# A change to a kernel

A Trainium2 kernel in Tile for eight cores. Each change is traced through the code before it is run; then its result is given, and at the end why.

## The reference

~~~python
import numpy as np
import jax
import jax.numpy as jnp
def _softmax(x, axis=-1):
    return jax.nn.softmax(x, axis=axis)
def _gelu(x):
    return jax.nn.gelu(x, approximate=True)
def _silu(x):
    return jax.nn.silu(x)
def _sigmoid(x):
    return jax.nn.sigmoid(x)
def _layernorm(x, axis=-1, eps=1e-05):
    m = jnp.mean(x, axis=axis, keepdims=True)
    v = jnp.var(x, axis=axis, keepdims=True)
    return (x - m) / jnp.sqrt(v + eps)
def _scatter_add(tgt, idx, src, axis=0):
    return tgt.at[idx].add(src)
def _segment_sum(src, seg, n):
    return jax.ops.segment_sum(src, seg, n)
kernel_name = 'mk_adaln_d1_jaxref_r4_bd6188'
def setup_float32(seed: int=0):
    np.random.seed(seed)
    _w = jnp.asarray
    def _L0_attn_setup():
        import jax, jax.numpy as jnp
        import numpy as np
        D_MODEL = 256
        N_HEADS = 16
        SEQ_LEN = 512
        BATCH = 4
        D_HEAD = D_MODEL // N_HEADS
        key = jax.random.key(0)
        ks = jax.random.split(key, 5)
        s = 1.0 / np.sqrt(D_MODEL)
        x = jax.random.normal(ks[0], (BATCH, SEQ_LEN, D_MODEL), dtype=jnp.float32)
        W_qkv = jax.random.uniform(ks[1], (3 * D_MODEL, D_MODEL), jnp.float32, -s, s)
        b_qkv = jax.random.uniform(ks[2], (3 * D_MODEL,), jnp.float32, -s, s)
        W_o = jax.random.uniform(ks[3], (D_MODEL, D_MODEL), jnp.float32, -s, s)
        b_o = jax.random.uniform(ks[4], (D_MODEL,), jnp.float32, -s, s)
        return {'x': x, 'W_qkv': W_qkv, 'b_qkv': b_qkv, 'W_o': W_o, 'b_o': b_o}
    _L0_attn_in = _L0_attn_setup()
    def _L0_ffn_setup():
        import jax, jax.numpy as jnp
        import numpy as np
        D_MODEL, D_FF, N_EXPERTS, TOP_K = (256, 512, 8, 2)
        B, S = (2, 512)
        key = jax.random.key(0)
        k1, k2, k3, k4 = jax.random.split(key, 4)
        scale = 0.02
        return {'x': jax.random.normal(k1, (B, S, D_MODEL), dtype=jnp.float32), 'gate_w': jax.random.normal(k2, (D_MODEL, N_EXPERTS), dtype=jnp.float32) * scale, 'w1': jax.random.normal(k3, (N_EXPERTS, D_MODEL, D_FF), dtype=jnp.float32) * scale, 'w2': jax.random.normal(k4, (N_EXPERTS, D_FF, D_MODEL), dtype=jnp.float32) * scale}
    _L0_ffn_in = _L0_ffn_setup()
    _L0_c = _w((lambda *s: np.random.randn(*s).astype(np.float32) * 0.05)(4, 256))
    _L0_wmod = _w((lambda *s: np.random.randn(*s).astype(np.float32) * 0.05)(256, 6 * 256) * 256 ** (-0.5))
    _d = {'L0_attn_x': _L0_attn_in['x'], 'L0_attn_W_qkv': _L0_attn_in['W_qkv'], 'L0_attn_b_qkv': _L0_attn_in['b_qkv'], 'L0_attn_W_o': _L0_attn_in['W_o'], 'L0_attn_b_o': _L0_attn_in['b_o'], 'L0_ffn_gate_w': _L0_ffn_in['gate_w'], 'L0_ffn_w1': _L0_ffn_in['w1'], 'L0_ffn_w2': _L0_ffn_in['w2'], 'L0_c': _L0_c, 'L0_wmod': _L0_wmod}
    _x0 = _d['L0_attn_x']
    _d['L0_attn_x'] = jax.random.normal(jax.random.fold_in(jax.random.key(0), 1), (4, 1024, 256), dtype=_x0.dtype)
    del _x0
    return _d
def reference_float32(L0_attn_x, L0_attn_W_qkv, L0_attn_b_qkv, L0_attn_W_o, L0_attn_b_o, L0_ffn_gate_w, L0_ffn_w1, L0_ffn_w2, L0_c, L0_wmod):
    def _L0_attn_ref(x, W_qkv, b_qkv, W_o, b_o):
        import jax, jax.numpy as jnp
        import numpy as np
        D_MODEL = 256
        N_HEADS = 16
        SEQ_LEN = 512
        BATCH = 4
        D_HEAD = D_MODEL // N_HEADS
        b, t, d = x.shape
        qkv = x @ W_qkv.T + b_qkv
        qkv = qkv.reshape(b, t, 3, N_HEADS, D_HEAD)
        Q, K, V = jnp.moveaxis(qkv, 2, 0)
        Q = Q.transpose(0, 2, 1, 3)
        K = K.transpose(0, 2, 1, 3)
        V = V.transpose(0, 2, 1, 3)
        scores = jnp.einsum('bhqd,bhkd->bhqk', Q, K) / np.sqrt(D_HEAD)
        causal = jnp.triu(jnp.full((t, t), -jnp.inf, dtype=scores.dtype), k=1)
        attn = jax.nn.softmax(scores + causal, axis=-1)
        O = jnp.einsum('bhqk,bhkd->bhqd', attn, V)
        O = O.transpose(0, 2, 1, 3).reshape(b, t, d)
        return O @ W_o.T + b_o
    def _L0_ffn_ref(x, gate_w, w1, w2):
        import jax, jax.numpy as jnp
        import numpy as np
        D_MODEL, D_FF, N_EXPERTS, TOP_K = (256, 512, 8, 2)
        B, S = (2, 512)
        router_logits = jnp.einsum('bsd,de->bse', x, gate_w)
        top_logits, top_idx = jax.lax.top_k(router_logits, TOP_K)
        top_w = jax.nn.softmax(top_logits, axis=-1)
        combine = jnp.sum(jax.nn.one_hot(top_idx, N_EXPERTS, dtype=x.dtype) * top_w[..., None], axis=-2)
        h = jax.nn.silu(jnp.einsum('bsd,edf->ebsf', x, w1))
        y = jnp.einsum('ebsf,efd->ebsd', h, w2)
        out = jnp.einsum('ebsd,bse->bsd', y, combine)
        return out
    x = L0_attn_x
    mod = (_silu(L0_c) @ L0_wmod).reshape(L0_c.shape[0], 6, 1, -1)
    sa, ca, ga, sb, cb, gb = (mod[:, 0], mod[:, 1], mod[:, 2], mod[:, 3], mod[:, 4], mod[:, 5])
    ga = (2 * (ga >= 0) - 1) * jnp.maximum(jnp.abs(ga), 0.25)
    gb = (2 * (gb >= 0) - 1) * jnp.maximum(jnp.abs(gb), 0.25)
    h = _layernorm(x, axis=-1) * (1 + ca) + sa
    x = x + ga * _L0_attn_ref(h, L0_attn_W_qkv, L0_attn_b_qkv, L0_attn_W_o, L0_attn_b_o)
    h = _layernorm(x, axis=-1) * (1 + cb) + sb
    x = x + gb * _L0_ffn_ref(h, L0_ffn_gate_w, L0_ffn_w1, L0_ffn_w2)
    return x
_drawn_inputs = setup_float32
def setup_float32(seed=0):
    import zlib
    import numpy as np
    out = dict(_drawn_inputs(seed))
    spreads = {}
    factors = {'L0_attn_W_qkv': 7.467,
     'L0_attn_b_qkv': 8.0,
     'L0_attn_W_o': 5.903,
     'L0_attn_b_o': 21.513,
     'L0_ffn_gate_w': 4.912,
     'L0_ffn_w1': 4.274,
     'L0_ffn_w2': 4.233,
     'L0_c': 3.062,
     'L0_wmod': 3.011}
    for name, (base, spread) in spreads.items():
        noise = np.random.default_rng([zlib.crc32(name.encode()), seed]).standard_normal(out[name].shape)
        drawn = base * np.exp(spread * noise) if base else spread * noise
        out[name] = jnp.asarray(drawn.astype(out[name].dtype))
    for name, factor in factors.items():
        out[name] = (out[name] * factor).astype(out[name].dtype)
    return out
def setup_inputs():
    return {k: jnp.asarray(v).astype(jnp.bfloat16) for k, v in setup_float32(0).items()}
def reference(**inputs):
    out = reference_float32(**{k: v.astype(jnp.float32) for k, v in inputs.items()})
    return jax.tree.map(lambda v: v.astype(jnp.bfloat16), out)
~~~

## The kernel

This version passes the check below.

~~~python
from contextlib import ExitStack
import ml_dtypes
import numpy as np
from concourse import bass, mybir
FP = mybir.dt.float32
BF = mybir.dt.bfloat16
HF = mybir.dt.float16
ALU = mybir.AluOpType
ACTF = mybir.ActivationFunctionType
AX = mybir.AxisListType
NEG = -1e30
ORDER = (1, 3, 2, 0)
RANKS = {}
MANUAL = set()
def input_shard_spec():
    return {
        "L0_attn_x": (("core_a", "core_b"), None, None),
        "L0_c": (("core_a", "core_b"), None),
    }
def _tables():
    bf = ml_dtypes.bfloat16
    ident = np.eye(128, dtype=np.float32)
    c = np.arange(64)
    tri = np.where(c[:, None] <= c[None, :], 0.0, NEG).astype(np.float32)
    mask = np.zeros((128, 64), np.float32)
    mask[:64] = tri
    maskq = np.zeros((128, 2, 64), np.float32)
    maskq[:64, 0] = tri.T
    maskq[64:, 1] = tri.T
    ktab = np.zeros((128, 1024), np.float32)
    qtab = np.zeros((2, 128, 512), np.float32)
    ki, kr = np.arange(1024) // 128, (np.arange(1024) % 128) // 64
    qi = np.arange(512) // 64
    for a in range(4):
        for i in range(8):
            ktab[32 * a + 17 + i] = np.where((ki == i) & (kr == 1), 1024.0, 0.0)
            for p in range(2):
                qtab[p, 32 * a + 17 + i] = np.where((i > qi) | ((i == qi) & (p == 0)), -57344.0, 0.0)
            if i:
                ktab[32 * a + 24 + i] = np.where((ki == i) & (kr == 0), 1024.0, 0.0)
                qtab[:, 32 * a + 24 + i] = np.where(i > qi, -57344.0, 0.0)
    perm = np.zeros((2, 128, 128), np.float32)
    for p in range(2):
        for n in range(128):
            perm[p, (n % 64) + 64 * (p if n < 64 else 1 - p), n] = 1.0
    ktab[0] = 1.0
    qtab[:, 0] = 1.0
    qtab[:, 1:] *= 0.25
    idq = np.zeros((128, 2, 4, 128), np.float32)
    idq[:] = ident[:, None, None, :]
    idq[0] = 0.0
    idq[0, 1, :, 16::32] = 1.0
    return [t.astype(bf) for t in (ident, mask, maskq, ktab, qtab, idq)] + [ident.astype(np.float16), perm.astype(np.float16), ident]
class Plan:
    def __init__(self, slots, ranks):
        self.tasks = []
        self.ranks = ranks
        self.names = []
        self.free = dict(slots)
    def add(self, eng, dur, fn, deps=(), prio=5.0, acq=None, rel=None, lat=0.0, kind=None, grp=None, name=None):
        self.names.append(name)
        self.tasks.append((eng, dur, fn, tuple(d for d in deps if d is not None), self.ranks.get(name, prio), acq, rel, lat, kind, grp))
        return len(self.tasks) - 1
    def run(self, emit=True):
        SEM, SWITCH = 0.15, 1.3
        n = len(self.tasks)
        free = dict(self.free)
        end = [None] * n
        engines = sorted({t[0] for t in self.tasks})
        busy = {e: 0.0 for e in engines}
        todo = {e: sorted((i for i in range(n) if self.tasks[i][0] == e), key=lambda i: (self.tasks[i][4], i)) for e in engines}
        releases = []
        order = []
        table, hold, ups, otile = "E", None, None, None
        silus, nups = {}, {}
        t = 0.0
        while any(todo.values()):
            for r in [r for r in releases if r[0] <= t + 1e-9]:
                free[r[1]] += 1
                releases.remove(r)
            moved = False
            for e in engines:
                if busy[e] > t + 1e-9:
                    continue
                for i in todo[e]:
                    _, dur, _, deps, _, acq, rel, lat, kind, grp = self.tasks[i]
                    if any(end[d] is None or end[d] + (SEM if self.tasks[d][0] != e else 0.05) > t + 1e-9 for d in deps):
                        continue
                    if acq == "o" and otile == grp:
                        acq = None
                    if acq is not None and free[acq] <= 0:
                        continue
                    if kind == "S" and hold not in (None, grp) or kind == "E" and hold is not None:
                        continue
                    if kind == "up" and ups not in (None, grp) or kind == "score" and ups is not None:
                        continue
                    if kind in ("E", "S") and table != kind:
                        dur += SWITCH
                        table = kind
                    if kind == "S":
                        silus[grp] = silus.get(grp, 0) + 1
                        hold = grp if silus[grp] < 4 else None
                    if kind == "up":
                        nups[grp] = nups.get(grp, 0) + 1
                        ups = grp if nups[grp] < 4 else None
                    if acq is not None:
                        free[acq] -= 1
                        if acq == "o":
                            otile = grp
                    busy[e] = t + dur
                    end[i] = t + dur + lat
                    if rel is not None:
                        releases.append((t + dur + SEM, rel))
                    todo[e].remove(i)
                    order.append(i)
                    moved = True
                    break
            if not moved:
                nxt = [b for b in busy.values() if b > t + 1e-9] + [r[0] for r in releases if r[0] > t + 1e-9]
                nxt += [x + d for x in end if x is not None for d in (0.05, SEM) if x + d > t + 1e-9]
                assert nxt, "plan is stuck"
                t = min(nxt)
        if emit:
            for i in order:
                self.tasks[i][2]()
        return max(end), order, end
def kernel(tc, ins, outs):
    nc = tc.nc
    out = outs[0]
    x = ins["L0_attn_x"]
    c = ins["L0_c"]
    wqkv = ins["L0_attn_W_qkv"]
    bqkv = ins["L0_attn_b_qkv"]
    wo = ins["L0_attn_W_o"]
    bo = ins["L0_attn_b_o"]
    gw = ins["L0_ffn_gate_w"]
    w1 = ins["L0_ffn_w1"]
    w2 = ins["L0_ffn_w2"]
    wmod = ins["L0_wmod"]
    names = ("tid", "tmask", "tmaskq", "tktab", "tqtab", "tidq", "tidh", "tperm", "tidf")
    t_id, t_mask, t_maskq, t_ktab, t_qtab, t_idq, t_idh, t_perm, t_idf = [nc.inline_tensor(a, name=n) for a, n in zip(_tables(), names)]
    with ExitStack() as st:
        cp = st.enter_context(tc.sbuf_pool(name="const", bufs=1))
        wk = st.enter_context(tc.sbuf_pool(name="work", bufs=4))
        ps_s = st.enter_context(tc.psum_pool(name="ps_s", bufs=2))
        ps_o = st.enter_context(tc.psum_pool(name="ps_o", bufs=1))
        ps_m = st.enter_context(tc.psum_pool(name="ps_m", bufs=2))
        ps_c = st.enter_context(tc.psum_pool(name="ps_c", bufs=1))
        def bank(name, shape=(128, 512), dt=FP):
            return ps_m.tile(list(shape), dt, name=name, tag="m")
        def chain(name, shape=(128, 512), dt=FP):
            return ps_c.tile(list(shape), dt, name=name, tag="c")
        def big(name, shape=(128, 2, 512), dt=FP):
            return ps_s.tile(list(shape), dt, name=name, tag="s")
        xn = cp.tile([128, 8, 256], BF, name="xn")
        xv = x[0].rearrange("(t p) d -> p t d", p=128)
        wmods = cp.tile([128, 2, 1536], BF, name="wmods")
        wmv = wmod.rearrange("(k p) n -> p k n", p=128)
        wqn = cp.tile([128, 6, 256], BF, name="wqn")
        crow = cp.tile([1, 256], BF, name="crow")
        identb = cp.tile([128, 128], BF, name="identb")
        idq = cp.tile([128, 2, 4, 128], BF, name="idq")
        brow = cp.tile([1, 1024], BF, name="brow")
        permh = cp.tile([128, 128], HF, name="permh")
        qtab = cp.tile([128, 512], BF, name="qtab")
        ktab = cp.tile([128, 1024], BF, name="ktab")
        maskb = cp.tile([128, 64], BF, name="maskb")
        maskq = cp.tile([128, 2, 64], BF, name="maskq")
        identh = cp.tile([128, 128], HF, name="identh")
        won = cp.tile([128, 2, 256], BF, name="won")
        identf = cp.tile([128, 128], FP, name="identf")
        gwb = cp.tile([128, 2, 8], BF, name="gwb")
        xo = cp.tile([128, 4, 256], BF, name="xo")
        zer = cp.tile([128, 512], BF, name="zer")
        ones = cp.tile([1, 128], BF, name="ones")
        neghalf = cp.tile([128, 8], FP, name="neghalf")
        wT = cp.tile([128, 2, 2, 16, 32], BF, name="wT")
        wvT = cp.tile([128, 2, 256], BF, name="wvT")
        vv = cp.tile([128, 8, 16, 17], HF, name="vv")
        QTz = cp.tile([128, 4, 4, 4, 128], HF, name="QTz")
        def manual(engines=None):
            return tc.manual_schedule() if engines is None else tc.manual_schedule(engines=engines)
        pro = ExitStack()
        pro.enter_context(manual())
        nc.sync.dma_start(out=crow[:], in_=c[:, :])
        nc.scalar.dma_start(out=xn[:, 0:4, :], in_=xv[:, 0:4, :])
        nc.scalar.dma_start(out=wqn[:], in_=wqkv.rearrange("(o p) d -> p o d", p=128))
        nc.sync.dma_start(out=identb[:], in_=t_id[:, :])
        par = nc.sync.partition_id() % 2
        nc.scalar.dma_start(out=wmods[:, :, 0:512], in_=wmv[:, :, 0:512])
        nc.scalar.dma_start(out=xn[:, 4:8, :], in_=xv[:, 4:8, :])
        nc.sync.dma_start(out=permh[:], in_=t_perm[bass.ds(par, 1), :, :].rearrange("o p c -> (o p) c"))
        nc.sync.dma_start(out=brow[:, 0:768], in_=bqkv[:].unsqueeze(0))
        nc.sync.dma_start(out=idq[:], in_=t_idq[:, :, :, :])
        nc.sync.dma_start(out=ktab[:], in_=t_ktab[:, :])
        nc.sync.dma_start(out=qtab[:], in_=t_qtab[bass.ds(par, 1), :, :].rearrange("o p c -> (o p) c"))
        nc.sync.dma_start(out=maskq[:], in_=t_maskq[:, :, :])
        nc.sync.dma_start(out=identh[:], in_=t_idh[:, :])
        nc.sync.dma_start(out=maskb[:], in_=t_mask[:, :])
        nc.sync.dma_start(out=wmods[:, :, 512:1536], in_=wmv[:, :, 512:1536])
        nc.sync.dma_start(out=won[:], in_=wo.rearrange("(o p) d -> p o d", p=128))
        nc.sync.dma_start(out=brow[:, 768:1024], in_=bo[:].unsqueeze(0))
        nc.sync.dma_start(out=identf[:], in_=t_idf[:, :])
        nc.sync.dma_start(out=gwb[:], in_=gw.rearrange("(k p) n -> p k n", p=128))
        xov = x[0].rearrange("(j s r c) d -> r s c j d", j=4, s=2, r=2, c=64)[bass.ds(par, 1)]
        for h in range(2):
            nc.sync.dma_start(out=xo[64 * h:64 * h + 64, :, :], in_=xov[:, h].rearrange("o c j d -> (o c) j d"))
        w1s = cp.tile([128, 8, 2, 512], BF, name="w1s")
        w2s = cp.tile([128, 8, 4, 256], BF, name="w2s")
        def load_experts():
            for e in range(8):
                nc.sync.dma_start(out=w1s[:, e], in_=w1[e].rearrange("(k p) n -> p k n", p=128))
                nc.sync.dma_start(out=w2s[:, e], in_=w2[e].rearrange("(k p) n -> p k n", p=128))
        nc.vector.memset(zer[:], 0.0)
        nc.vector.memset(ones[:], 1.0)
        nc.vector.memset(QTz[:, :, 0:2, :, :], 0.0)
        nc.gpsimd.memset(neghalf[:], -0.5)
        nc.gpsimd.memset(wT[:], 0.0)
        junk = chain("junk")
        def warm(n, w=512):
            for _ in range(n):
                nc.tensor.matmul(junk[:, 0:w], lhsT=zer[:, 0:128], rhs=zer[:, 0:w], start=True, stop=True, skip_group_check=True)
        warm(7)
        cc_ps = bank("cc_ps")
        for k in range(2):
            nc.tensor.matmul(cc_ps[:, k:k + 1], lhsT=crow[:, 128 * k:128 * k + 128], rhs=ones[:, 0:1], start=True, stop=True)
        cth = cp.tile([128, 2], FP, name="cth")
        ccol = cp.tile([128, 2], FP, name="ccol")
        sc = cp.tile([128, 2], BF, name="sc")
        def tanh_c():
            nc.scalar.activation(cth[:], cc_ps[:, 0:2], ACTF.Tanh, scale=0.5)
        def sc_cols():
            nc.vector.tensor_scalar_mul(ccol[:], cc_ps[:, 0:2], 0.5)
            nc.vector.scalar_tensor_tensor(sc[:], cth[:], 1.0, ccol[:], ALU.add, ALU.mult)
        mcol = cp.tile([128, 10], FP, name="mcol")
        def modcols(base, cols, alloc):
            mc_ps = alloc("mc_ps")
            for i, col in enumerate(cols):
                for m in range(2):
                    for k in range(2):
                        nc.tensor.matmul(mc_ps[:, 2 * i + m:2 * i + m + 1], lhsT=wmods[:, k, col + 128 * m:col + 128 * m + 128],
                                         rhs=sc[:, k:k + 1], start=(k == 0), stop=(k == 1))
            nc.vector.tensor_copy(mcol[:, base:base + 4], mc_ps[:, 0:4])
            nc.vector.tensor_scalar_add(mcol[:, base + 2:base + 4], mcol[:, base + 2:base + 4], 1.0)
        wps = big("wps", (128, 2, 8, 128), BF)
        def wtrans():
            for t in (2, 3, 0, 1, 4, 5):
                for k in range(2):
                    nc.tensor.transpose(wps[:, k, t, :], wqn[:, t, 128 * k:128 * k + 128], identb[:])
            nc.scalar.copy(wT[:, :, 1, :, 0:16], wps[:, :, 2:4, :].rearrange("p k t (h d) -> p k (t h) d", d=16))
            nc.scalar.activation(wT[:, :, 0, :, 0:16], wps[:, :, 0:2, :].rearrange("p k t (h d) -> p k (t h) d", d=16), ACTF.Copy, scale=0.25)
            nc.scalar.copy(wvT[:], wps[:, :, 4:6, :].rearrange("p k t c -> p k (t c)"))
        st1 = cp.tile([128, 8, 6], FP, name="st1")
        mv1 = cp.tile([128, 8, 2], FP, name="mv1")
        rs1 = cp.tile([128, 8], FP, name="rs1")
        xh = cp.tile([128, 8, 256], HF, name="xh")
        hT = cp.tile([128, 2, 1024], HF, name="hT")
        hTv = hT[:].rearrange("p k (i r c) -> p k i r c", r=2, i=8)
        KT = cp.tile([128, 4, 1024], HF, name="KT")
        def ln_stats(half):
            for t in range(4 * half, 4 * half + 4):
                nc.vector.bn_stats(st1[:, t, :], xn[:, t, :])
        def ln_rstd(half):
            ts = slice(4 * half, 4 * half + 4)
            for t in range(4 * half, 4 * half + 4):
                nc.vector.bn_aggr(mv1[:, t, :], st1[:, t, :])
            nc.vector.tensor_scalar_add(rs1[:, ts], mv1[:, ts, 1], 1e-5)
            nc.gpsimd.tensor_tensor(rs1[:, ts], rs1[:, ts], neghalf[:, 0:4], ALU.pow)
        def ln_norm(half):
            for t in range(4 * half, 4 * half + 4):
                nc.vector.tensor_scalar(xh[:, t, :], xn[:, t, :], mv1[:, t, 0:1], rs1[:, t:t + 1], ALU.subtract, ALU.mult)
        def hT_mm(half, k, tp2=None):
            tp = bank("tp", (128, 4, 128)) if half == 0 else tp2[:, k]
            for i in range(4):
                nc.tensor.matmul(tp[:, i, :], lhsT=xh[:, 4 * half + i, 128 * k:128 * k + 128], rhs=permh[:], start=True, stop=True, skip_group_check=True)
                if half == 0 and k == 0:
                    warm(1, 256)
            return tp
        def hT_evac(half, k, tp, act):
            dst = hT[:, k, 512 * half:512 * half + 512]
            src = tp.rearrange("p i c -> p (i c)")
            if act:
                nc.scalar.activation(dst, src, ACTF.Identity, scale=mcol[:, 2 + k:3 + k], bias=mcol[:, k:k + 1])
            else:
                nc.vector.tensor_scalar(dst, src, mcol[:, 2 + k:3 + k], mcol[:, k:k + 1], ALU.mult, ALU.add)
        def k_mm(n, gp):
            pp = big("pp")
            for gi in range(2):
                g = 2 * gp + gi
                for k in range(2):
                    nc.tensor.matmul(pp[:, gi, :], lhsT=wT[:, k, 1, 4 * g:4 * g + 4, :].rearrange("p a b -> p (a b)"), rhs=hT[:, k, 512 * n:512 * n + 512], start=(k == 0), stop=False)
                nc.tensor.matmul(pp[:, gi, :], lhsT=idq[:, 1, g, :], rhs=ktab[:, 512 * n:512 * n + 512], start=False, stop=True)
            return pp
        def k_evac(n, gp, pp):
            nc.scalar.copy(KT[:, 2 * gp:2 * gp + 2, 512 * n:512 * n + 512], pp[:])
        def q_mm(n, gp):
            pp = bank("ppq", (128, 2, 256))
            for gi in range(2):
                g = 2 * gp + gi
                for k in range(2):
                    nc.tensor.matmul(pp[:, gi, :], lhsT=wT[:, k, 0, 4 * g:4 * g + 4, :].rearrange("p a b -> p (a b)"), rhs=hTv[:, k, 4 * n:4 * n + 4, 0, :],
                                     start=(k == 0), stop=False, skip_group_check=True)
                nc.tensor.matmul(pp[:, gi, :], lhsT=idq[:, 0, g, :], rhs=qtab[:, 256 * n:256 * n + 256], start=False, stop=True, skip_group_check=True)
            return pp
        def q_evac(n, gp, pp, act):
            for a in range(4):
                rows = slice(32 * a, 32 * a + 32)
                dst = QTz[rows, 2 * gp:2 * gp + 2, 2 * n:2 * n + 2, a, :]
                src = pp[rows].rearrange("p g (j q) -> p g j q", j=2)
                if act:
                    nc.scalar.copy(dst, src)
                else:
                    nc.vector.tensor_copy(dst, src)
        def q_mm4(n):
            pp = big("ppq4", (128, 4, 256))
            for g in range(4):
                for k in range(2):
                    nc.tensor.matmul(pp[:, g, :], lhsT=wT[:, k, 0, 4 * g:4 * g + 4, :].rearrange("p a b -> p (a b)"), rhs=hTv[:, k, 4 * n:4 * n + 4, 0, :],
                                     start=(k == 0), stop=False, skip_group_check=True)
                nc.tensor.matmul(pp[:, g, :], lhsT=idq[:, 0, g, :], rhs=qtab[:, 256 * n:256 * n + 256], start=False, stop=True, skip_group_check=True)
            return pp
        def q_evac4(n, pp):
            for a in range(4):
                rows = slice(32 * a, 32 * a + 32)
                nc.scalar.copy(QTz[rows, :, 2 * n:2 * n + 2, a, :], pp[rows].rearrange("p g (j q) -> p g j q", j=2))
        def v_mm(n):
            pv = big("pv", (128, 4, 256))
            for i in range(4):
                kt = 4 * n + i
                for k in range(2):
                    nc.tensor.matmul(pv[:, i, :], lhsT=hT[:, k, 128 * kt:128 * kt + 128], rhs=wvT[:, k, :], start=(k == 0), stop=(k == 1), skip_group_check=True)
            return pv
        def v_evac(n, pv):
            nc.scalar.copy(vv[:, 4 * n:4 * n + 4, :, 0:16], pv[:].rearrange("p i (h d) -> p i h d", h=16))
        grow = cp.tile([128, 256], FP, name="grow")
        woTg = cp.tile([128, 2, 256], HF, name="woTg")
        xres = cp.tile([128, 4, 256], FP, name="xres")
        gw32 = cp.tile([128, 2, 8], FP, name="gw32")
        gcol = cp.tile([128, 8], FP, name="gcol")
        gsg = cp.tile([128, 4], FP, name="gsg")
        bvh = cp.tile([128, 2], HF, name="bvh")
        wong = cp.tile([128, 2, 256], HF, name="wong")
        gabo = cp.tile([128, 2], FP, name="gabo")
        gbc = cp.tile([128, 4, 128], FP, name="gbc")
        grow1 = cp.tile([128, 256], FP, name="grow1")
        w2g = cp.tile([128, 2, 4, 256], BF, name="w2g")
        L = {}
        def ls_cols():
            L["mc"] = mc = chain("mc2")
            for i, col in enumerate((768, 1024, 512, 1280)):
                for m in range(2):
                    for k in range(2):
                        nc.tensor.matmul(mc[:, 2 * i + m:2 * i + m + 1], lhsT=wmods[:, k, col + 128 * m:col + 128 * m + 128],
                                         rhs=sc[:, k:k + 1], start=(k == 0), stop=(k == 1), skip_group_check=True)
            for i in range(4):
                nc.tensor.matmul(mc[:, 8 + i:9 + i], lhsT=brow[:, 512 + 128 * i:640 + 128 * i], rhs=ones[:, 0:1], start=True, stop=True, skip_group_check=True)
        def ls_clip():
            mc = L["mc"]
            nc.vector.tensor_copy(gcol[:], mc[:, 4:12])
            nc.vector.tensor_copy(mcol[:, 4:8], mc[:, 0:4])
            nc.vector.tensor_scalar(gsg[:], gcol[:, 0:4], 0.0, 2.0, ALU.is_ge, ALU.mult)
            nc.vector.tensor_scalar_add(mcol[:, 6:8], mcol[:, 6:8], 1.0)
            nc.vector.tensor_scalar_add(gsg[:], gsg[:], -1.0)
            nc.vector.tensor_copy(bvh[:], gcol[:, 4:6])
            nc.vector.tensor_mul(gcol[:, 0:4], gcol[:, 0:4], gsg[:])
            nc.vector.scalar_tensor_tensor(gcol[:, 0:4], gcol[:, 0:4], 0.25, gsg[:], ALU.max, ALU.mult)
        def ls_wong():
            for t in range(2):
                nc.scalar.activation(wong[:, t, :], won[:, t, :], ACTF.Copy, scale=gcol[:, t:t + 1])
        def ls_wot():
            L["wo"] = chain("wo_ps", (128, 2, 2, 128), HF)
            for t in range(2):
                for k in range(2):
                    nc.tensor.transpose(L["wo"][:, k, t, :], wong[:, t, 128 * k:128 * k + 128], identh[:])
        def ls_wotg():
            nc.scalar.copy(woTg[:], L["wo"][:].rearrange("p k t c -> p k (t c)"))
        def ls_bo():
            L["bo"] = chain("bo_ps")
            for t in range(2):
                for k in range(2):
                    nc.tensor.matmul(L["bo"][:, t:t + 1], lhsT=woTg[:, k, 128 * t:128 * t + 128], rhs=bvh[:, k:k + 1], start=(k == 0), stop=(k == 1))
        def ls_gabo():
            nc.vector.tensor_mul(gabo[:], gcol[:, 6:8], gcol[:, 0:2])
            nc.vector.tensor_add(gabo[:], gabo[:], L["bo"][:, 0:2])
        def ls_gbc():
            nc.gpsimd.tensor_copy(gbc[:, 0:2, :], gabo[:].unsqueeze(2).to_broadcast([128, 2, 128]))
            nc.gpsimd.tensor_copy(gbc[:, 2:4, :], gcol[:, 2:4].unsqueeze(2).to_broadcast([128, 2, 128]))
        def ls_gr():
            L["gr"] = chain("gr_ps")
            for i in range(4):
                nc.tensor.matmul(L["gr"][:, 128 * i:128 * i + 128], lhsT=gbc[:, i, :], rhs=identf[:], start=True, stop=True, skip_group_check=True)
        def ls_grow():
            nc.scalar.copy(grow1[:], L["gr"][:, 0:256])
            nc.scalar.copy(grow[:], L["gr"][:, 256:512])
        def ls_xres():
            for j in range(4):
                nc.gpsimd.tensor_add(xres[:, j, :], xo[:, j, :], grow1[:])
            nc.gpsimd.tensor_copy(gw32[:], gwb[:])
        outb = [cp.tile([128, 256], BF, name=f"outb{j}") for j in range(4)]
        every = [cp.tile([128, 8, 256], BF, name=f"every{j}") for j in range(4)]
        h2T = cp.tile([128, 2, 512], HF, name="h2T")
        x2s = cp.tile([128, 4, 256], FP, name="x2s")
        cws = cp.tile([128, 4, 8], FP, name="cws")
        accs = cp.tile([128, 4, 256], FP, name="accs")
        nc.scalar.activation(cth[:], zer[:, 0:2], ACTF.Tanh)
        ln_stats(0)
        ln_rstd(0)
        tanh_c()
        sc_cols()
        wtrans()
        modcols(0, (0, 256), bank)
        warm(2, 256)
        ln_norm(0)
        tps = [hT_mm(0, k) for k in range(2)]
        for k in range(2):
            hT_evac(0, k, tps[k][:], k == 0)
        warm(3, 256)
        b16 = idq[0:1].rearrange("o t g (a e) -> o t (g a) e", e=32)
        nc.vector.tensor_scalar_mul(b16[:, 0, :, 0:16], brow[:, 0:256].rearrange("o (h d) -> o h d", d=16), 0.25)
        nc.vector.tensor_copy(b16[:, 1, :, 0:16], brow[:, 256:512].rearrange("o (h d) -> o h d", d=16))
        ln_stats(1)
        ln_rstd(1)
        pp = k_mm(0, 0)
        k_evac(0, 0, pp)
        pp = q_mm(0, 0)
        q_evac(0, 0, pp, False)
        ln_norm(1)
        nc.gpsimd.memset(vv[:, :, :, 16:17], 1.0)
        nc.gpsimd.memset(QTz[:, :, 2:4, :, :], 0.0)
        plan = Plan({"s": 2, "m": 2, "c": 1, "o": 1, "P": 4, "PD": 3, "gg": 4}, RANKS)
        add = plan.add
        B = {}
        ready = {"K0": None, "K1": None}
        def put(key, f):
            def g():
                B[key] = f()
            return g
        add("DVE", 4.5, lambda: None, prio=-10.0)
        c1 = add("CLK", 4.3, lambda: None)
        c2 = add("CLK", 1.0, lambda: None, [c1])
        k0 = add("PE", 1.6, put(("k0",), lambda: k_mm(0, 1)), prio=0.8, acq="s", name="k0p")
        k0 = add("ACT", 0.91, lambda: k_evac(0, 1, B["k0",]), [k0], prio=0.8, rel="s", name="k0e")
        q0 = add("PE", 0.8, put(("q0",), lambda: q_mm(0, 1)), prio=0.8, acq="m", name="q0p")
        q0 = add("ACT", 1.92, lambda: q_evac(0, 1, B["q0",], True), [q0], prio=0.8, rel="m", name="q0e")
        def hT_both():
            tp = big("tp2h", (128, 2, 4, 128))
            for k in range(2):
                hT_mm(1, k, tp)
            return tp
        hm = add("PE", 1.0, put(("hT",), hT_both), [c2], prio=1.0, acq="s", name="hp")
        he = add("ACT", 1.35, lambda: [hT_evac(1, k, B["hT",][:, k], True) for k in range(2)], [hm], prio=1.0, rel="s", name="he")
        def vtask(n, deps, prio):
            m = add("PE", 1.1, put(("v", n), lambda: v_mm(n)), deps, prio=prio, acq="s", name=f"vp{n}")
            return add("ACT", 0.91, lambda: v_evac(n, B["v", n]), [m], prio=prio, rel="s", name=f"ve{n}")
        v0 = vtask(0, [], 1.05)
        kdone = []
        for gp in range(2):
            m = add("PE", 1.6, put(("k", gp), lambda gp=gp: k_mm(1, gp)), [he], prio=1.1, acq="s", name=f"kp{gp}")
            kdone.append(add("ACT", 0.91, lambda gp=gp: k_evac(1, gp, B["k", gp]), [m], prio=1.1, rel="s", name=f"ke{gp}"))
        m = add("PE", 1.6, put(("q",), lambda: q_mm4(1)), [he], prio=1.2, acq="s", name="qp")
        q1 = add("ACT", 3.62, lambda: q_evac4(1, B["q",]), [m], prio=1.2, rel="s", name="qe")
        v1 = vtask(1, [he], 1.3)
        add("SP", 0.5, load_experts, prio=9.0)
        l1 = add("PE", 0.6, ls_cols, prio=1.5, acq="c", name="late")
        l2 = add("DVE", 1.0, ls_clip, [l1], prio=1.5, rel="c", name="late")
        l3 = add("ACT", 0.8, ls_wong, [l2], prio=1.5, name="late")
        l4 = add("PE", 0.4, ls_wot, [l3], prio=1.5, acq="c", name="late")
        l5 = add("ACT", 0.48, ls_wotg, [l4], prio=1.5, rel="c", name="late")
        l6 = add("PE", 0.2, ls_bo, [l5], prio=1.5, acq="c", name="late")
        l7 = add("DVE", 0.3, ls_gabo, [l6], prio=1.5, rel="c", name="late")
        l8 = add("POOL", 0.7, ls_gbc, [l7])
        l9 = add("PE", 1.0, ls_gr, [l8], prio=1.5, acq="c", name="late")
        l10 = add("ACT", 0.6, ls_grow, [l9], prio=1.5, rel="c", name="late")
        lx = add("POOL", 2.7, ls_xres, [l10])
        c3 = add("CLK", 18.0, lambda: None, [c2])
        lw = [add("POOL", 2.4, lambda e=e: nc.gpsimd.tensor_mul(w2g[:, e], w2s[:, 6 + e], grow[:].unsqueeze(1).to_broadcast([128, 4, 256])), [l10, c3], prio=8.0) for e in range(2)]
        def plan_max(j, gp, base):
            nk = 256 * (j + 1)
            cmx = cp.tile([128, 2, 8], FP, name=f"cmx{j}{gp}")
            def mm(key, k0, w, hs):
                M = B[key] = bank("M")
                for i, hl in enumerate(hs):
                    g, a = 2 * gp + hl // 4, hl % 4
                    nc.tensor.matmul(M[:, w * i:w * i + w], lhsT=QTz[:, g, j, a, :], rhs=KT[:, g, k0:k0 + w], start=(i == 0), stop=True, skip_group_check=True)
                if k0 + w == nk:
                    nh = len(hs)
                    d = M[:, 512 - 256 * nh:512].rearrange("p (h t r c) -> p h t r c", h=nh, t=2, r=2)
                    for i in range(nh):
                        nc.tensor.matmul(d[:, i, :, 0, :], lhsT=identb[:], rhs=maskq[:], start=False, stop=True, skip_group_check=True)
            def red(key, k0, hs):
                nc.vector.reduce_max(cmx[:, k0 // 512, hs[0]:hs[0] + len(hs)], B[key][:].rearrange("p (h c) -> p h c", h=len(hs)), axis=AX.X)
            rs = []
            for c0 in range(0, nk, 512):
                w = min(512, nk - c0)
                for hs in ([[h] for h in range(8)] if w == 512 else [[h, h + 1] for h in range(0, 8, 2)]):
                    key = ("M", j, gp, c0, hs[0])
                    deps = [kdone[gp]] if c0 >= 512 else [k0] if gp else []
                    deps.append(q1 if j >= 2 else q0 if gp else c1)
                    m = add("PE", 0.27 + 0.07 * len(hs) * (c0 + w == nk), lambda key=key, c0=c0, w=w, hs=hs: mm(key, c0, w, hs), deps, prio=base, acq="m", name=f"M{j}{gp}")
                    rs.append(add("DVE", 0.6, lambda key=key, c0=c0, hs=hs: red(key, c0, hs), [m], prio=base, rel="m", name=f"R{j}{gp}"))
            def f_c16():
                cm = cmx[:, 0, :]
                if nk > 512:
                    cm2 = wk.tile([128, 8], FP, name="cm2")
                    nc.vector.tensor_max(cm2[:], cmx[:, 0, :], cmx[:, 1, :])
                    cm = cm2[:]
                c16 = B["c16", j, gp] = wk.tile([128, 8], HF, name="c16")
                nc.vector.tensor_scalar_mul(c16[:], cm, -1.0)
            def f_ct():
                ct = B["ct", j, gp] = chain("ct", (4, 2, 128), HF)
                for gi in range(2):
                    nc.tensor.transpose(ct[:, gi, :], B["c16", j, gp][:, 4 * gi:4 * gi + 4], identh[:])
            def f_nm():
                nm = B["nm", j, gp] = wk.tile([4, 2, 128], HF, name="nm")
                nc.vector.tensor_copy(nm[:], B["ct", j, gp][:])
            def f_row(a, eng):
                eng.dma_start(out=QTz[32 * a + 16:32 * a + 17, 2 * gp:2 * gp + 2, j, a, :], in_=B["nm", j, gp][a:a + 1, :, :])
            t1 = add("DVE", 0.35, f_c16, rs, prio=0.3, name=f"fin{j}{gp}")
            t2 = add("PE", 0.25, f_ct, [t1], prio=0.3, acq="c", name=f"fin{j}{gp}")
            t3 = add("DVE", 0.2, f_nm, [t2], prio=0.3, rel="c", name=f"fin{j}{gp}")
            return [add("SP" if a % 2 == 0 else "POOL", 0.55, lambda a=a: f_row(a, nc.sync if a % 2 == 0 else nc.gpsimd), [t3], prio=0.0, lat=2.2) for a in range(4)]
        Os = {}
        PD = [cp.tile([128, 4, 256], HF, name=f"PD{i}") for i in range(3)]
        for t in PD:
            nc.gpsimd.memset(t[:, :, 0:64], 0.0)
        pdn = [0]
        def plan_exp(j, gp, rows, base):
            pvs = []
            for g in (2 * gp, 2 * gp + 1):
                for u in range(j + 1):
                    kts = (2 * j + 1, 2 * j) if u == 0 else (2 * u - 2, 2 * u - 1)
                    key = (j, g, u)
                    def score(key=key, g=g, u=u, kts=kts):
                        S = B["S", key] = big("S")
                        if u == 0:
                            A = S[:, 0, :].rearrange("p (b a c) -> p b a c", b=2, a=4)
                            nc.tensor.matmul(A[:, 0], lhsT=KT[:, g, 128 * kts[0]:128 * kts[0] + 128], rhs=QTz[:, g, j, :, 64:128], start=True, stop=True, skip_group_check=True)
                            for half in range(2):
                                o = A[:, 1] if half == 0 else S[:, 1, 0:256].rearrange("p (a c) -> p a c", a=4)
                                nc.tensor.matmul(o, lhsT=KT[:, g, 128 * kts[1]:128 * kts[1] + 128], rhs=QTz[:, g, j, :, 64 * half:64 * half + 64],
                                                 start=(half == 1), stop=True, skip_group_check=True)
                            nc.tensor.matmul(S[:, 0, :].rearrange("p (b c) -> p b c", c=64), lhsT=identb[:], rhs=maskb[:].unsqueeze(1).to_broadcast([128, 8, 64]),
                                             start=False, stop=True, skip_group_check=True)
                        else:
                            for i, kt in enumerate(kts):
                                nc.tensor.matmul(S[:, i, :], lhsT=KT[:, g, 128 * kt:128 * kt + 128], rhs=QTz[:, g, j, :, :].rearrange("p a q -> p (a q)"),
                                                 start=True, stop=True, skip_group_check=True)
                    def expo(key=key, u=u):
                        S = B["S", key]
                        if u == 0:
                            P = B["P", key] = PD[pdn[0] % 3]
                            pdn[0] += 1
                            nc.scalar.activation(P[:].rearrange("p a (b c) -> p b a c", c=64)[:, 1:4], S[:].rearrange("p i (b a c) -> p (i b) a c", b=2, a=4)[:, 0:3], ACTF.Exp)
                        else:
                            P = B["P", key] = wk.tile([128, 2, 4, 128], HF, name="P")
                            nc.scalar.activation(P[:].rearrange("p i a q -> p i (a q)"), S[:], ACTF.Exp)
                    def pv(key=key, g=g, u=u, kts=kts):
                        first = j not in Os
                        if first:
                            Os[j] = ps_o.tile([128, 16, 17], FP, name="O")
                        P = B["P", key]
                        for i, kt in enumerate(kts):
                            for a in range(4):
                                nc.tensor.matmul(Os[j][:, 4 * g + a, :], lhsT=P[:, a, 128 * i:128 * i + 128] if u == 0 else P[:, i, a, :], rhs=vv[:, kt, 4 * g + a, :],
                                                 start=first, stop=True, skip_group_check=True)
                                first = False
                    t1 = add("PE", 0.53 + 0.13 * (u == 0), score, rows, prio=base + 0.02 * u, acq="s", kind="score", name=f"S{j}{g}")
                    t2 = add("ACT", 0.91 - 0.21 * (u == 0), expo, [t1], prio=base, rel="s", acq="PD" if u == 0 else "P", kind="E", name=f"X{j}{g}")
                    pvs.append(add("PE", 0.21, pv, [t2, v1 if kts[0] >= 4 else v0], prio=base - 0.05, acq="o", rel="PD" if u == 0 else "P", grp=j, name=f"V{j}{g}"))
            return pvs
        def plan_post(j, pvs):
            x2 = x2s[:, j, :]
            cw = cws[:, j, :]
            V = {}
            def w(name, shape, dt=FP):
                V[name] = wk.tile(shape, dt, name=name)
                return V[name]
            def a1():
                nc.vector.reciprocal(w("rl", [128, 16])[:], Os[j][:, :, 16])
                nc.vector.tensor_mul(w("On", [128, 16, 16], HF)[:], Os[j][:, :, 0:16], V["rl"][:].unsqueeze(2).to_broadcast([128, 16, 16]))
            def a2():
                V["ot"] = chain("ot", (128, 2, 128), HF)
                for k in range(2):
                    nc.tensor.transpose(V["ot"][:, k, :], V["On"][:, 8 * k:8 * k + 8, :].rearrange("p h d -> p (h d)"), identh[:])
            def a3():
                nc.vector.tensor_copy(w("oT", [128, 2, 128], HF)[:], V["ot"][:])
            def a4():
                V["ap"] = chain("ap_")
                for k in range(2):
                    nc.tensor.matmul(V["ap"][:, 0:256], lhsT=V["oT"][:, k, :], rhs=woTg[:, k, :], start=(k == 0), stop=(k == 1))
            def a5():
                nc.vector.tensor_add(x2, V["ap"][:, 0:256], xres[:, j, :])
                nc.vector.bn_stats(w("st2", [128, 6])[:], x2)
                nc.vector.bn_aggr(w("mv2", [128, 2])[:], V["st2"][:])
                nc.vector.tensor_scalar_add(w("rs2", [128, 1])[:], V["mv2"][:, 1:2], 1e-5)
            def a6():
                nc.gpsimd.tensor_tensor(V["rs2"][:], V["rs2"][:], neghalf[:, 0:1], ALU.pow)
            def a7():
                nc.vector.tensor_scalar(w("xh2", [128, 256])[:], x2, V["mv2"][:, 0:1], V["rs2"][:], ALU.subtract, ALU.mult)
            def a8():
                V["tp2"] = chain("tp2", (128, 2, 128))
                for k in range(2):
                    nc.tensor.transpose(V["tp2"][:, k, :], V["xh2"][:, 128 * k:128 * k + 128], identf[:])
            def a9():
                w("h2f", [128, 2, 128])
                for k in range(2):
                    nc.vector.tensor_scalar(V["h2f"][:, k, :], V["tp2"][:, k, :], mcol[:, 6 + k:7 + k], mcol[:, 4 + k:5 + k], ALU.mult, ALU.add)
            def b1():
                nc.gpsimd.tensor_copy(h2T[:, :, 128 * j:128 * j + 128], V["h2f"][:])
            def b2():
                V["lg"] = chain("lg")
                for k in range(2):
                    nc.tensor.matmul(V["lg"][:, 0:8], lhsT=V["h2f"][:, k, :], rhs=gw32[:, k, :], start=(k == 0), stop=(k == 1))
            def b3():
                nc.vector.tensor_copy(w("lgs", [128, 8])[:], V["lg"][:, 0:8])
                nc.vector.max(w("m8", [128, 8])[:], V["lgs"][:])
                nc.vector.tensor_scalar_mul(w("nm1", [128, 1])[:], V["m8"][:, 0:1], -1.0)
            def b4():
                nc.scalar.activation(w("ee", [128, 8])[:], V["lgs"][:], ACTF.Exp, bias=V["nm1"][:])
            def b5():
                nc.vector.scalar_tensor_tensor(cw, V["lgs"][:], V["m8"][:, 1:2], V["ee"][:], ALU.is_ge, ALU.mult, accum_out=w("csum", [128, 1])[:])
                nc.vector.reciprocal(V["csum"][:], V["csum"][:])
                nc.vector.tensor_scalar_mul(cw, cw, V["csum"][:])
            t = add("DVE", 0.55, a1, pvs, prio=0.1, rel="o", name=f"post{j}")
            t = add("PE", 0.15, a2, [t], prio=0.1, acq="c", name=f"post{j}")
            t = add("DVE", 0.2, a3, [t], prio=0.1, rel="c", name=f"post{j}")
            t = add("PE", 0.28, a4, [t, l5], prio=0.1, acq="c", name=f"post{j}")
            t = add("DVE", 1.2, a5, [t, lx], prio=0.1, rel="c", name=f"post{j}")
            t = add("POOL", 0.98, a6, [t], prio=-1.0)
            t = add("DVE", 0.28, a7, [t], prio=0.1, name=f"post{j}")
            t = add("PE", 0.55, a8, [t], prio=0.1, acq="c", name=f"post{j}")
            t = add("DVE", 0.66, a9, [t, l2], prio=0.1, rel="c", name=f"post{j}")
            th = add("POOL", 0.34, b1, [t], prio=-1.0)
            t = add("PE", 0.15, b2, [t, lx], prio=0.1, acq="c", name=f"post{j}")
            t = add("DVE", 0.5, b3, [t], prio=0.1, rel="c", name=f"post{j}")
            t = add("ACT", 0.2, b4, [t], prio=0.1, kind="E", name=f"post{j}")
            t = add("DVE", 0.6, b5, [t], prio=0.1, name=f"post{j}")
            return th, t
        def plan_moe(j, th, tc_, base):
            ts = slice(128 * j, 128 * j + 128)
            acc = accs[:, j, :]
            def up(e0):
                hp = B["hp", j, e0] = big("hp", (128, 2, 4, 128))
                for i in range(2):
                    for ft in range(4):
                        for k in range(2):
                            nc.tensor.matmul(hp[:, i, ft, :], lhsT=w1s[:, e0 + i, k, 128 * ft:128 * ft + 128], rhs=h2T[:, k, ts], start=(k == 0), stop=(k == 1))
            def silu(e0):
                gg = B["gg", j, e0] = wk.tile([128, 2, 4, 128], BF, name="gg")
                nc.scalar.activation(gg[:], B["hp", j, e0][:], ACTF.Silu)
            def down(e0, es):
                yp = B["yp", j, e0, es[0]] = bank("yp", (128, 2, 256))
                for i in es:
                    w = w2g[:, i] if e0 == 6 else w2s[:, e0 + i]
                    for ft in range(4):
                        nc.tensor.matmul(yp[:, i, :], lhsT=B["gg", j, e0][:, i, ft, :], rhs=w[:, ft, :], start=(ft == 0), stop=(ft == 3))
            def comb(e0, es):
                for i in es:
                    yp = B["yp", j, e0, es[0]]
                    c1 = cws[:, j, e0 + i:e0 + i + 1]
                    if e0 + i == 0:
                        nc.vector.tensor_scalar_mul(acc, yp[:, i, :], c1)
                    else:
                        nc.vector.scalar_tensor_tensor(outb[j][:] if e0 + i == 7 else acc, yp[:, i, :], c1, acc, ALU.mult, ALU.add)
            last = j == order[-1]
            def fin():
                nc.vector.tensor_mul(acc, acc, grow[:])
                nc.vector.tensor_add(acc, acc, x2s[:, j, :])
            def send():
                B["n", j] = cl.remote_dma_broadcast_einops(every[j][:], outb[j][:], remote_sem=cl.sems[j], repeat="R p f -> S p R f")
            def recv():
                cl.wait_inc(cl.sems[j], B["n", j], acquire=[every[j][:]])
            def store(h, p, eng):
                ov = out.rearrange("b (j s r c) d -> r s j c b d", j=4, s=2, r=2, c=64)
                eng.dma_start(out=ov[p, h, j], in_=every[j][64 * h:64 * h + 64].rearrange("q (b p) d -> q p b d", p=2)[:, p])
            prev = tc_
            for e0 in range(0, 8, 2):
                t = add("PE", 1.06, lambda e0=e0: up(e0), [th], prio=base, acq="s", kind="up", grp=j, name=f"U{j}")
                t = add("ACT", 0.91, lambda e0=e0: silu(e0), [t], prio=base, rel="s", acq="gg", kind="S", grp=j, name=f"G{j}")
                if e0 == 6:
                    prev = add("DVE", 0.8, fin, [prev, l10], prio=0.9, name=f"F{j}")
                for es in ([0], [1]) if last and e0 == 6 else ([0, 1],):
                    n = len(es)
                    d = add("PE", 0.53 * n, lambda e0=e0, es=es: down(e0, es), [t, tc_] + lw * (e0 == 6), prio=1.7, acq="m", rel="gg" if es[-1] else None, name=f"D{j}")
                    prev = add("DVE", 0.4 * n, lambda e0=e0, es=es: comb(e0, es), [d, prev], prio=1.0, rel="m", name=f"C{j}")
            t = add("POOL", 0.1, send, [prev], prio=0.0, lat=9.0)
            t = add("POOL", 0.1, recv, [t], prio=9.0)
            for i in range(4):
                on_pool = last and i >= 2
                eng = nc.gpsimd if on_pool else nc.scalar if last and i == 1 else nc.sync
                add("POOL" if on_pool else "SP", 0.55, lambda i=i, eng=eng: store(i // 2, i % 2, eng), [t], prio=9.5 if on_pool else 5.0)
        order = ORDER
        G = [(j, gp) for j in order for gp in range(2)]
        rows = [plan_max(j, gp, 0.9 if i == 0 else 2.0 + 0.1 * i) for i, (j, gp) in enumerate(G)]
        for n, j in enumerate(order):
            pvs = [p for gp in range(2) for p in plan_exp(j, gp, rows[2 * n + gp], 3.0 + 0.1 * (2 * n + gp))]
            th, tw = plan_post(j, pvs)
            plan_moe(j, th, tw, 4.0 + 0.1 * n)
        with tc.collective(replica_groups=[list(range(8))], shared_outs=[e[:] for e in every], sems=4) as cl:
            span, _, _ = plan.run()
        pro.close()
~~~

## The check

Each version is built for the chip and then run in the instruction-level simulator with its race detector on. The run must end, and the outputs must be finite and agree with the reference within bounds. A version can fail by a data race, a semaphore race, a deadlock, NaN or inf, wrong values, a read of memory that it has not written, or a refusal by the build. The simulator fills memory that was never written with NaN and refuses most reads of bytes that still belong to an earlier tile. Tile gives a tile its slot at its first write; tiles of one tag take their slots in the order in which the code first writes them, while other ready work may be reordered; a deadlock over slots is found when the kernel is built.

## Change 1, to the kernel above

~~~diff
--- before.py
+++ after.py
@@ -10,7 +10,16 @@
 AX = mybir.AxisListType
 NEG = -1e30
 ORDER = (1, 3, 2, 0)
-RANKS = {}
+RANKS = {"C0": 3.26, "C1": 1.83, "C2": 0.64, "C3": 5.55, "D0": 1.57, "D1": 2.22, "D2": 6.44, "D3": 6.56, "F0": 0.68, "F1": 1.17, "F2": 2.21, "F3": 2.62, "G0":
+         3.91, "G1": 3.72, "G2": 2.09, "G3": 3.84, "M00": 6.10, "M01": 5.25, "M10": -12.74, "M11": -6.73, "M20": -3.82, "M21": 2.39, "M30": -6.30,
+         "M31": 0.07, "R00": 4.27, "R01": 2.10, "R10": 0.33, "R11": 2.97, "R20": 3.29, "R21": 0.66, "R30": 0.22, "R31": 0.21, "S00": 1.17, "S01":
+         5.85, "S02": 2.37, "S03": 4.84, "S13": 2.40, "S20": 4.99, "S21": 5.98, "S30": 3.04, "S31": 2.48, "S32": 0.60, "S33": 3.91, "U0": 1.60, "U1":
+         5.99, "U2": 5.33, "V01": 2.90, "V02": 4.11, "V03": 5.08, "V10": 4.06, "V11": 2.09, "V13": 2.70, "V20": 3.18, "V21": 2.28, "V22": 7.39, "V23":
+         3.08, "V30": 6.57, "V31": 5.18, "V32": 2.22, "V33": 5.85, "X00": 4.47, "X01": 3.71, "X02": 2.17, "X03": 0.77, "X10": 4.62, "X11": 5.79,
+         "X12": 3.73, "X13": 5.28, "X20": 0.90, "X21": 4.56, "X22": 6.63, "X23": 0.29, "X30": 4.71, "X31": 4.61, "X32": 4.22, "X33": 3.62, "fin00":
+         1.02, "fin01": 2.31, "fin10": -0.35, "fin20": 3.63, "fin21": 2.00, "fin30": 2.36, "he": 6.74, "hp": -0.16, "k0e": 0.94, "k0p": 4.37, "ke0":
+         0.28, "ke1": 0.46, "kp0": -0.06, "kp1": 3.41, "late": 4.22, "post0": 5.00, "post1": -1.19, "post2": 0.23, "post3": -0.24, "q0e": 0.27, "q0p":
+         2.18, "qe": 2.91, "ve0": 3.25, "ve1": 3.58, "vp0": 1.92, "vp1": 1.91}
 MANUAL = set()
 def input_shard_spec():
     return {
@@ -523,7 +532,6 @@
         PD = [cp.tile([128, 4, 256], HF, name=f"PD{i}") for i in range(3)]
         for t in PD:
             nc.gpsimd.memset(t[:, :, 0:64], 0.0)
-        pdn = [0]
         def plan_exp(j, gp, rows, base):
             pvs = []
             for g in (2 * gp, 2 * gp + 1):
@@ -548,8 +556,7 @@
                     def expo(key=key, u=u):
                         S = B["S", key]
                         if u == 0:
-                            P = B["P", key] = PD[pdn[0] % 3]
-                            pdn[0] += 1
+                            P = B["P", key] = PD.pop(0)
                             nc.scalar.activation(P[:].rearrange("p a (b c) -> p b a c", c=64)[:, 1:4], S[:].rearrange("p i (b a c) -> p (i b) a c", b=2, a=4)[:, 0:3], ACTF.Exp)
                         else:
                             P = B["P", key] = wk.tile([128, 2, 4, 128], HF, name="P")
@@ -564,6 +571,8 @@
                                 nc.tensor.matmul(Os[j][:, 4 * g + a, :], lhsT=P[:, a, 128 * i:128 * i + 128] if u == 0 else P[:, i, a, :], rhs=vv[:, kt, 4 * g + a, :],
                                                  start=first, stop=True, skip_group_check=True)
                                 first = False
+                        if u == 0:
+                            PD.append(P)
                     t1 = add("PE", 0.53 + 0.13 * (u == 0), score, rows, prio=base + 0.02 * u, acq="s", kind="score", name=f"S{j}{g}")
                     t2 = add("ACT", 0.91 - 0.21 * (u == 0), expo, [t1], prio=base, rel="s", acq="PD" if u == 0 else "P", kind="E", name=f"X{j}{g}")
                     pvs.append(add("PE", 0.21, pv, [t2, v1 if kts[0] >= 4 else v0], prio=base - 0.05, acq="o", rel="PD" if u == 0 else "P", grp=j, name=f"V{j}{g}"))
~~~

### Trace

1. The diff, in order.
 - `RANKS` goes from empty to a table. `Plan.add` uses it as `self.ranks.get(name, prio)`, so it alters only the sort key of the tasks on PE, ACT and DVE, and thereby the emission order. No shape, pool or tag changes.
 - `pdn = [0]` goes.
 - `expo` at u == 0 takes `PD.pop(0)` in place of `PD[pdn[0] % 3]`. This touches three HF buffers [128, 4, 256].
 - `pv` gains `if u == 0: PD.append(P)` after its matmuls.

2. Is the list `PD` ever empty at `pop(0)`? `expo` at u == 0 carries `acq="PD"` with 3 slots, and `pv` carries `rel="PD"`. A release is entered as `releases.append((t + dur + SEM, rel))`, so a slot freed by a pv starting at t = 10.00 returns at 10.00 + 0.21 + 0.15 = 10.36. An expo that takes it is appended to `order` at 10.36 or later, after that pv. `run` calls the functions in `order`, so the append has run before the pop. First trips: the list has 3, and pops leave 2, 1, 0. The fourth u == 0 expo is held by `free[acq] <= 0` until one pv has returned a buffer. There are 4 tiles times 4 groups, so 16 pops and 16 appends. The list is never empty at a pop.

3. Can a buffer be overwritten before its pv reads it? With ranks such as X20 0.90 and X30 4.71, pvs may finish in another order than expos. A popped buffer was appended by its last reader, whose four heads times two kts of matmuls were emitted beforehand. The new ACT write therefore comes after those reads in traced order, and Tile, which derives its waits from access history, makes ACT wait for PE. `B["P", key]` keeps the right buffer per key. The buffers differ only in address.

4. Are the zero columns still there? `for t in PD: nc.gpsimd.memset(t[:, :, 0:64], 0.0)` runs before the plan, while all three are in the list. `expo` writes `(b c)` blocks 1 to 3, columns 64 to 255. Columns 0 to 63 stay zero in all three, whichever is popped.

5. Does any consumer now come before its producer under the new ranks? A task needs `end[d]` set for each dep, so dep order survives any key. What must hold is that the deps are complete.
 - `M` reads `QTz[:, g, j]` and `KT` up to nk. For j >= 2 the dep is q1; for gp = 1 with j < 2 it is q0; for gp = 0 with j < 2 the q_mm(0, 0) is in the prologue. K columns from 512 need `kdone[gp]`, and columns below 512 at gp = 1 need k0. M10 at -12.74 merely starts early, after c1.
 - `f_row` overwrites row 32a+16 after all of `rs`, and `M` must see that row at 0. Every M of that (j, gp) precedes `t1`, through its R. Closed.
 - `score` needs `rows`, thus all M of the pair, thus K up to 128 * (2j + 2) = nk.
 - `pv` needs v1 for kts[0] >= 4, else v0. For j = 1, u = 0 the kts are (3, 2), so v0 suffices.
 - `a4` needs l5, `a5` lx, `a9` l2, `b2` lx (for `gw32`), `fin` l10, and down at e0 == 6 needs lw.
 - `load_experts` on SP has no dep. At t = 0 nothing else on SP is ready, so it is emitted before any reader of `w1s` or `w2s`.

6. Do shared PSUM tiles suffer? `first = j not in Os` is decided at emission, so the first pv emitted for j carries `start=True` once, and the later ones do not. The Trainium skill's PSUM page says such a flag clears the bits over the whole bank and later matmuls overwrite where the bit is clear, so any order of heads yields the same sums. The next j cannot enter O until a1 releases "o". Tag "s" has 2 tiles of 2 banks, "m" 2, "c" 1 and "o" 1: 8 banks, unchanged.

7. Could slots deadlock? In the plan each of s, m, c, o, P and gg is taken only after a release by an already emitted reader. Take P: four live, and X number five comes after some V. Tile allocates from the free pool, so out-of-order readers free whichever slot they held, and each wait is on an earlier emitted instruction. `nm` and `c16` have 4 slots without an acquire. One (j, gp) costs at least four reductions of 0.6 on DVE, or 2.4, against POOL stalls of about 2.7, so five pending tiles do not build up.

8. Could the plan itself stop at `assert nxt, "plan is stuck"`? The candidate is tag c: `a4` takes c once l5 is done, and its release `a5` needs lx, which needs l9, which needs c. If a4 came before l9, nothing would move. "late" is now 4.22, behind most PE work. However l1 has no dep, and the early plan leaves PE idle whenever s and m are full (k and q wait on ACT, M on DVE at 0.6 each), so a low-ranked ready task is taken in the gaps. From l5 to l9 the chain is about 0.2 + 0.3 + 0.7 plus hand-offs. The first `a4`, for post1, needs eight M/R pairs per gp, a DMA latency of 2.2, and eight expos for j = 1 first, so l9 has several microseconds of lead. It is not proved by a complete run of the plan, but nothing printed points to failure.

9. The lock between silu and Exp: `hold` stays on j until four silus. gg has 4 slots, and D needs only tc_, so four silus can run without D when gg is free. Score is barred while `ups` is set, so one s slot always serves U. D of one j is issued in e0 order, since U, G and D share a rank each, so `comb` never waits on a yp that cannot get "m". A blockage would need gg still held by a j whose b4 has not run; the finished silus of that j clear `hold`, and the next j's silu cannot take a gg slot meanwhile, so b4 gets ACT.

10. Cross-core order: each core runs the same program, and each recv depends on its own send, with one semaphore per j. A core waiting in recv j waits on sends that were emitted earlier on its peers. The ranks name no POOL or SP task.

11. Weighing: the riskiest new access is the ACT write into a popped PD buffer, closed by `PD.append(P)` following the reading matmuls together with acq/rel "PD". The arithmetic per output is unchanged. The remaining doubt is the plan assertion in step 8 or 9, possible but not indicated. The forecast is that the version passes.

Verdict before the run: it passes the check (chance of passing: 88 in 100).

### Result

The version passed the check.

## Why change 1 passed

A near version produced NaN or inf:

~~~text
concourse.bass_interp.WorkerFailure: Worker process crashed during simulation: 4 (exit code 1), 6 (exit code 1)
Worker 4 raised bass_rust.NonfiniteError: rl_1658 has 64 nonfinite elements, 0.1953125%
(The other workers' errors are in this exception's `raised`, and on stderr.)
~~~

From that version to this one:

~~~diff
--- before.py
+++ after.py
@@ -533,5 +533,4 @@
         for t in PD:
             nc.gpsimd.memset(t[:, :, 0:64], 0.0)
-        pdn = [0]
         def plan_exp(j, gp, rows, base):
             pvs = []
@@ -558,6 +557,5 @@
                         S = B["S", key]
                         if u == 0:
-                            P = B["P", key] = PD[pdn[0] % 3]
-                            pdn[0] += 1
+                            P = B["P", key] = PD.pop(0)
                             nc.scalar.activation(P[:].rearrange("p a (b c) -> p b a c", c=64)[:, 1:4], S[:].rearrange("p i (b a c) -> p (i b) a c", b=2, a=4)[:, 0:3], ACTF.Exp)
                         else:
@@ -574,4 +572,6 @@
                                                  start=first, stop=True, skip_group_check=True)
                                 first = False
+                        if u == 0:
+                            PD.append(P)
                     t1 = add("PE", 0.53 + 0.13 * (u == 0), score, rows, prio=base + 0.02 * u, acq="s", kind="score", name=f"S{j}{g}")
                     t2 = add("ACT", 0.91 - 0.21 * (u == 0), expo, [t1], prio=base, rel="s", acq="PD" if u == 0 else "P", kind="E", name=f"X{j}{g}")
~~~

The place most likely to break was which `PD` buffer a diagonal block's `expo` writes. `acq="PD"` and `rel="PD"` count free buffers; they do not name them. The near version chose `PD[pdn[0] % 3]`, which matches the count only if the pvs release in the order in which the expos acquired. The ranks break that: `"V22": 7.39` against `"V23": 3.08`, for example, lets group 3's pv be emitted first. Its release admits the next expo, whose turn in the rotation can be group 2's buffer, not yet read. Tile orders accesses as they are emitted, so this is no race: the late pv simply reads another block's exponentials.

Here `PD.pop(0)` takes a buffer not used yet, or one that `PD.append(P)` returned after its reading matmuls were emitted, so no unread buffer is on the list.

The message names `rl`, the reciprocal of column 16 of `Os[j]`, the softmax denominator. Likely path: the foreign diagonal block was shifted by its own row maximum and underflowed to 0 in fp16, and the rest of the row had underflowed as well, so the sum was 0. The message does not name the tile or the pair.

The rule comes from the code. In the first kernel empty `RANKS` likely kept pvs in expo order.

On a chip. No chip run of this version is shown, and a pass in the simulator leaves that open.

The trace in hindsight. Steps 2 and 3 decided it: the slot count bounds the list, and the append follows the reads.

Step 9 is false in "D needs only tc_": the deps are `[t, tc_] + lw * (e0 == 6)`, so each down also needs its own silu, and the last pair needs the `w2g` products.

Step 10 is false in "A core waiting in recv j": `cl.wait_inc` by default executes nothing and holds no engine; later accesses to `every[j]`, the stores, wait.

Step 7's bound on `nm` and `c16`, and step 8's lead of l9 over the first a4, were estimates. The pass shows that neither these nor step 9's `hold` lock blocks anything under these ranks; it does not measure the margins, and it says nothing of other rank tables.

To carry over. When a scheduler's task ranks change, check every buffer picked by a rotating index behind a counted slot: the count protects the data only if releases keep acquisition order, or if the freed buffer itself is handed on.
